# A change to a kernel

A Trainium2 kernel in raw Bass. Each change is traced through the code before it is run; then its result is given, and at the end why.

## The inputs

From the reference program:

~~~python
kernel_name = 'mk_flamingo_gated_d1_seqx_r2_5f55a1'
~~~

The reference program's inputs, by name, type and shape:

~~~text
x: float32 [8, 512, 512]
ctx_1024: float32 [8, 512, 512]
g_xattn: float32 [1]
g_ffn: float32 [1]
L0_xattn_wqg: float32 [512]
L0_xattn_bqg: float32 [512]
L0_xattn_wkg: float32 [512]
L0_xattn_bkg: float32 [512]
L0_xattn_wvg: float32 [512]
L0_xattn_bvg: float32 [512]
L0_xattn_wql: float32 [512]
L0_xattn_bql: float32 [512]
L0_xattn_wkl: float32 [512]
L0_xattn_bkl: float32 [512]
L0_xattn_wvl: float32 [512]
L0_xattn_bvl: float32 [512]
L0_xattn_wp: float32 [512]
L0_xattn_bp: float32 [512]
L0_ffn_w1: float32 [2048, 512]
L0_ffn_b1: float32 [2048]
L0_ffn_w2: float32 [512, 2048]
L0_ffn_b2: float32 [512]
~~~

## The kernel

This version passes the check below. Parts that the changes do not touch are left out, as marked.

~~~python
from contextlib import ExitStack
import concourse.bass as bass
from concourse import mybir
P = 128
F32 = mybir.dt.float32
BF16 = mybir.dt.bfloat16
I16 = mybir.dt.int16
ALU = mybir.AluOpType
ACT = mybir.ActivationFunctionType
AX = mybir.AxisListType
EPS = 1e-5
QP = 127.0
MIN_RANGE = 1e-6
MAGIC = 12582912.0
def gated_xattn_ffn(nc, x, ctx, ctxT, gates, cols, turned, b2, rows, blocks, w1T, w2T, out):
    B, N, D = x.shape
    HID = w1T.shape[1]
    NH = D // P
    NT = N // P
    KH = HID // P
    T = B * NT
    SCALE = float(D) ** -0.5
    PIECES = 8
    PW = NH * HID // PIECES
    SLOTS = 3
    CH = 4
    CW = KH // CH * N
    SPILLED = B - SLOTS
    MAXIMA = B * CH - 2 + 2 * KH // CH
    PAIR = 2 * P + 1
    assert (B, N, D, HID) == (8, 512, 512, 2048)
    x_v = x.rearrange("b (p i) d -> b p i d", i=NT)
    ctx_v = ctx.rearrange("b (p i) d -> b p i d", i=NT)
    out_v = out.rearrange("b (p i) d -> b p i d", i=NT)
    w1_v = w1T.rearrange("(k p) (a n) -> p k a n", p=P, a=PIECES // NH)
    w2_v = w2T.rearrange("(q k p) n -> q p k n", p=P, q=PIECES)
    spill = nc.dram_tensor("spilled_hidden", (SPILLED * CH, P, CW), F32, kind="Internal").ap()
    with ExitStack() as es:
        def sb(name, shape, dt):
            return es.enter_context(nc.sbuf_tensor(name, shape, dt))
        def sem(name):
            return es.enter_context(nc.semaphore(name))
        X = sb("X", [P, B, NT, D], F32)
        w1q = sb("w1q", [P, NH * HID], BF16)
        w2q = sb("w2q", [P, KH * D], BF16)
        ring = sb("ring", [P, SLOTS * CH, CW], F32)
        mid = sb("mid", [P, 3072], F32)
        ident = sb("ident", [P, P], F32)
        identb = sb("identb", [P, P], BF16)
        colv = sb("colv", [P, 9 * NH + KH], F32)
        tg = sb("tg", [P, 2], F32)
        st = sb("st", [P, NT, 6], F32)
        mv = sb("mv", [P, NT, 2], F32)
        ve1 = sb("ve1", [P, NT], F32)
        nmean1 = sb("nmean1", [P, NT], F32)
        rstd1 = sb("rstd1", [P, NT], F32)
        nmr1 = sb("nmr1", [P, NT], F32)
        half = sb("half", [P, T], F32)
        acol = sb("acol", [P, 65], F32)
        wp2 = sb("wp2", [P, 2 * NH], F32)
        nb = sb("nb", [P, 2 * NH], F32)
        Z = sb("Z", [P, 2 * NH], F32)
        rZ = sb("rZ", [P, 2 * NH], F32)
        rw = sb("rw", [P, 2 * NH], F32)
        ve2 = sb("ve2", [P, T], F32)
        sums = sb("sums", [P, T], F32)
        nmean = sb("nmean", [P, T], F32)
        ssq = sb("ssq", [P, T], F32)
        mxd = sb("mxd", [P, T], F32)
        rstd = sb("rstd", [P, T], F32)
        recs = sb("recs", [P, T], F32)
        hmax = sb("hmax", [P, MAXIMA], F32)
        bias1 = sb("bias1", [P, KH], F32)
        sc = sb("sc", [P, 24], F32)
        (W1MAX, W1ALL, SW1, ISW1, W2MAX, W2ALL, SW2, ISW2, XMAX, XALL, XROOT, SX, ISX, S1,
         HMAX, HALL, SH, ISH, S2) = (sc[:, i:i + 1] for i in range(19))
        w1max, w2max4 = hmax[:, 0:4 * NH], hmax[:, 4 * NH:4 * NH + CH]
        flat = ring[:, :, :].rearrange("p c n -> p (c n)")
        place = [0]
        def cut(n):
            place[0] += n
            assert place[0] <= 2 * CH * CW
            return flat[:, place[0] - n:place[0]]
# ... lines 84 to 86 left out
        RUNS = NT * NH // 2 - 1
# ... lines 88 to 106 left out
        bpt = mid[:, 1536:2048]
        S_sb = mid[:, 2048:3072].rearrange("p (j e) -> p j e", e=P)
        xqT = mid[:, :].bitcast(BF16).rearrange("p (s k n) -> p s k n", s=SLOTS, k=NH)
        b2t = mid[:, 0:512]
        ring16 = ring[:, :, :].bitcast(I16)
        hq = w1q[:, :].rearrange("p (c k n) -> p c k n", c=CH, n=N)
        hq16 = w1q[:, :].bitcast(I16).rearrange("p (c k n) -> p c k n", c=CH, n=N)
        WQ, BQ, WV, BV = \
            [[colv[:, (4 * g + c) * NH:(4 * g + c + 1) * NH] for g in range(2)] for c in range(4)]
        WP = colv[:, 8 * NH:9 * NH]
        B1 = colv[:, 9 * NH:9 * NH + KH]
        PS = es.enter_context(nc.psum_tensor("PS", [P, 8, 512], F32))
# ... lines 119 to 125 left out
        OUT_BANK = [0, 1, 6, 7]
        def spread(bank):
            return PS[:, bank, 0:P]
        H_BANK = [0, 1, 2, 3, 6, 7]
        def hidden_bank(s, h):
            return H_BANK[(KH * s + h) % len(H_BANK)]
# ... lines 132 to 166 left out
        w2_step, w2y_done, w2q_done = (sem(n) for n in ("w2_step", "w2y_done", "w2q_done"))
        xs_step, xs_pow, scales = (sem(n) for n in ("xs_step", "xs_pow", "scales"))
        y_done, xq_done, xT_done, xqT_done = (sem(n) for n in ("y_done", "xq_done", "xT_done", "xqT_done"))
        h_done, gelu_done, hm_done = (sem(n) for n in ("h_done", "gelu_done", "hm_done"))
        spilled = [sem(f"spilled{s}") for s in range(SLOTS)]
        back_in = [[sem(f"back_in{s}_{c}") for c in range(CH)] for s in range(SLOTS)]
        hs_step, hscale = sem("hs_step"), sem("hscale")
        b2_done, xb_done, hy_done, hq_done = (sem(n) for n in ("b2_done", "xb_done", "hy_done", "hq_done"))
        hq_used = [sem(f"hq_used{c}") for c in range(CH - 1)]
        product_done = sem("product_done")
        hq_half = sem("hq_half")
        out_done, stored = sem("out_done"), sem("stored")
        def keys(b, i, a, h):
            return k_sb[b % 2][:, i, a, h * (P + 1):h * (P + 1) + P]
        def key_tile(b, i):
            k = k_sb[b % 2][:, i]
            return bass.AP(tensor=k.tensor, offset=k.offset, ap=[k.ap[0], [PAIR, NH // 2], [P + 1, 2], [1, P]])
        def key_loads(b):
            return 48 * (b // 2) + 48
        def loads(b):
            return 16 * (b // 2) + 16
        def wait(eng, semaphore, n):
            if n > 0:
                eng.wait_ge(semaphore, n)
        def groups(eng, body):
            for g in range(B):
                body(g, g % SLOTS, g // SLOTS, g == B - 1)
        def positions(eng, body):
            for p in range(B):
                body(p, (p + SPILLED) % B, (p + SPILLED) % SLOTS, p // SLOTS, p % 2)
        def out_parts(p, i):
            return [(0, D // 2), (D // 2, D // 2)] if isinstance(p, int) and (p, i) == (B - 1, NT - 1) else [(0, D)]
        block = es.enter_context(nc.Block())
        @block.sync
        def _(sp):
            def load_x(b):
                sp.dma_start(X[:, b, :, :], x_v[b]).then_inc(x_in[b], 16)
            def load_k(b):
                wait(sp, ks_step, 3 * (b - 1))
                wait(sp, g_done, b - 1)
                k, c = k_flat[b % 2], ctx_v[b].rearrange("p i d -> p (i d)")
                sp.dma_start(k[:, P + 1:P + 1 + RUNS * PAIR].rearrange("p (r e) -> p r e", e=PAIR)[:, :, 0:2 * P],
                             c[:, P:P + RUNS * 2 * P].rearrange("p (r e) -> p r e", e=2 * P)).then_inc(k_in[b % 2], 16)
                sp.dma_start(keys(b, 0, 0, 0), c[:, 0:P]).then_inc(k_in[b % 2], 16)
                sp.dma_start(keys(b, NT - 1, NH // 2 - 1, 1), c[:, NT * D - P:NT * D]).then_inc(k_in[b % 2], 16)
            def load_cT(b):
                wait(sp, o_done, 4 * (b - 1))
                sp.dma_start(cT_sb[b % 2], ctxT[b]).then_inc(cT_in[b % 2], 16)
            def load_w1(k):
                sp.dma_start(w_stage.rearrange("p (k a n) -> p k a n", k=NH, n=PW)[:, k], w1_v[:, k]).then_inc(w1_in[k], 16)
# ... lines 217 to 246 left out
            for g in range(SPILLED):
                for c in range(CH):
                    sp.wait_ge(gelu_done, KH * g + (c + 1) * KH // CH + len(H_BANK))
                    sp.dma_start(spill[g * CH + c], ring[:, (g % SLOTS) * CH + c, :]).then_inc(spilled[g % SLOTS], 16)
            for p in range(B):
                if p + SLOTS < B:
                    g, s = (p + SLOTS + SPILLED) % B, (p + SPILLED) % SLOTS
                    for c in range(CH):
                        sp.wait_ge(hq_done, KH * p + (c + 1) * KH // CH)
                        if p == 0 and c == 0:
                            for n in range(SLOTS):
                                sp.wait_ge(spilled[n], 16 * CH * len(range(n, SPILLED, SLOTS)) + 1)
                        sp.dma_start(ring[:, s * CH + c, :], spill[g * CH + c]).then_inc(back_in[s][c], 16)
                if p >= 1:
                    g = (p - 1 + SPILLED) % B
                    sp.wait_ge(out_done, NT * (p + 2))
                    sp.dma_start(out_v[g], X[:, g, :, :]).then_inc(stored, 16)
            g = (B - 1 + SPILLED) % B
            parts = [(i, a, n) for i in range(NT) for a, n in out_parts(B - 1, i)]
            for m, (i, a, n) in enumerate(parts):
                sp.wait_ge(out_done, NT * (B + 1) + m + 1)
                sp.dma_start(out_v[g, :, i, a:a + n], X[:, g, i, a:a + n]).then_inc(stored, 16)
            sp.wait_ge(stored, 16 * (B - 1 + len(parts)))
        @block.gpsimd
        def _(pool):
            for semaphore in [xqT_done, hm_done, product_done] + spilled + hq_used + [a for c in back_in for a in c]:
                pool.sem_inc(semaphore, 1)
            nc.gpsimd.memset(ident[:, :], 0.0).then_inc(zeroed, 1)
            nc.gpsimd.memset(half[:, :], -0.5).then_inc(consts, 1)
            nc.gpsimd.memset(sel, 0.0).then_inc(zeroed, 1)
            nc.gpsimd.memset(first_row, 0.0).then_inc(zeroed, 1)
            nc.gpsimd.memset(ones, 1.0).then_inc(ones_ready, 1)
            for s in range(2):
                nc.gpsimd.memset(k_sb[s][:, :, :, P:P + 1], 1.0).then_inc(consts, 1)
            pool.wait_ge(zeroed, 3)
            nc.gpsimd.affine_select(out=ident[:, :], in_=ident[:, :], compare_op=ALU.not_equal, fill=1.0, base=0,
                                    pattern=[[-1, P]], channel_multiplier=1).then_inc(ident_ready, 1)
            for g in range(2):
                nc.gpsimd.memset(sel[:, 32 * g + NH:32 * g + 2 * NH], 1.0).then_inc(consts, 1)
            for h in range(NH):
                pool.wait_ge(consts, 5 + h)
# ... lines 288 to 305 left out
            def key_rows(b):
                pool.wait_ge(kc_done, b - 1)
                nc.gpsimd.tensor_tensor(Rh[0:64, :], Rh[0:64, :], rowc[0:64, :], ALU.mult).then_inc(rh_done, 1)
# ... lines 309 to 333 left out
            for b in range(-2, B + 1):
# ... lines 335 to 361 left out
                if 0 <= b < B - 2:
                    weighted(b + 1)
            pool.wait_ge(xs_step, 4)
            nc.gpsimd.tensor_tensor(XROOT, XALL, half[:, 0:1], ALU.pow).then_inc(xs_pow, 1)
            pool.wait_ge(w2_step, 8)
            pool.wait_ge(mxd_done, B)
            for n, q in enumerate(range(CH)):
                w = w_stage[:, q * CW:(q + 1) * CW]
                nc.gpsimd.tensor_scalar(w, w, ISW2, MAGIC, ALU.mult, ALU.add).then_inc(w2y_done, 1)
                pool.wait_ge(w2y_done, n + 1)
                nc.gpsimd.tensor_scalar(w2q[:, q * CW:(q + 1) * CW], w, -MAGIC, 1.0,
                                        ALU.add, ALU.mult).then_inc(w2q_done, 1)
        @block.scalar
        def _(act):
            act.dma_start(row_vectors, rows).then_inc(rows_in, 16)
            act.dma_start(colv[:, :], cols).then_inc(cols_in, 16)
            act.dma_start(tg[:, :], gates.to_broadcast([P, 2])).then_inc(gates_in, 16)
            act.dma_start(acol[:, :], turned).then_inc(blocks_in, 16)
            act.dma_start(rowc[0:64, :], blocks).then_inc(blocks_in, 16)
            act.wait_ge(gates_in, 16)
            nc.scalar.activation(tg[:, :], tg[:, :], ACT.Tanh).then_inc(tanh_ready, 1)
            def squares(b, tiles):
                out = q_sb[0].rearrange("p i h d -> p i (h d)") if b == B - 1 else sq_sb
# ... lines 385 to 405 left out
            def key_copy(b):
                act.wait_ge(sk_done, b + 1)
                act.wait_ge(r_done, b)
                nc.scalar.activation(Rh[0:64, :], psK, ACT.Identity, scale=1.0, bias=acol[0:64, 64:65]).then_inc(kc_done, 1)
            def left_rows(b):
                act.wait_ge(aT_done, b + 1)
                wait(act, r_done, b)
                nc.scalar.activation(L_sb[0:64, :], psA, ACT.Copy).then_inc(L_done, 1)
# ... lines 414 to 476 left out
            for k in (1, 3):
                nc.scalar.activation(ring16[:, 3, k * N:(k + 1) * N], PS[:, 2 + k, :], ACT.Copy,
                                     scale=ISX).then_inc(ya_done, 1)
            act.wait_ge(scales, 1)
            def group(g, s, turn, last):
                act.wait_ge(spilled[s], 16 * CH * turn + 1)
                for h in range(KH):
                    c = h // (KH // CH)
                    if h == 0:
                        act.wait_ge(hm_done, turn * (CH * SLOTS) + 1)
                    if g == 1 and h == KH // 2:
                        act.wait_ge(xT_done, 3)
                    if g == 2 and h % (KH // CH) == 0:
                        act.wait_ge(w2q_done, c + 1)
                    act.wait_ge(h_done, KH * g + h + 1)
                    nc.scalar.activation(ring[:, s * CH + c, (h % CH) * N:(h % CH + 1) * N], PS[:, hidden_bank(s, h), :], ACT.Gelu,
                                         scale=S1, bias=bias1[:, h:h + 1]).then_inc(gelu_done, 1)
            groups(act, group)
            act.wait_ge(h_done, KH * B)
            act.dma_start(b2t, b2.to_broadcast([P, D])).then_inc(b2_in, 16)
            act.wait_ge(hscale, 1)
            for k in range(2 * KH // CH):
                c, n = k // (KH // CH), k % (KH // CH)
                a = N // 2 if k == 0 else 0
                nc.scalar.activation(hq16[:, c, n, a:N], ring[:, (SPILLED % SLOTS) * CH + c, n * N + a:(n + 1) * N],
                                     ACT.Copy, scale=ISH).then_inc(hy_done, 1)
            def chunk(s, turn, c):
                act.wait_ge(back_in[s][c], 16 * turn + 1)
                nc.scalar.activation(ring16[:, s * CH + c, 0:CW], ring[:, s * CH + c, :], ACT.Copy,
                                     scale=ISH).then_inc(hy_done, KH // CH)
            def position(p, g, s, turn, par):
                for c in range(2 if p == 0 else 1, CH):
                    chunk(s, turn, c)
                if not (isinstance(p, int) and p == B - 1):
                    n = (s + 1) % SLOTS
                    chunk(n, turn + (1 if n == SPILLED % SLOTS else 0), 0)
            positions(act, position)
        @block.vector
        def _(dve):
            V = nc.vector
            dve.sem_inc(out_done, 2 * NT)
            def normalise(b):
                dve.wait_ge(nmr_done, b + 1)
                for i in (2, 3):
                    V.tensor_scalar(q_sb[b % 2][:, i].rearrange("p h d -> p (h d)"), X[:, b, i, :], rstd1[:, i:i + 1],
                                    nmr1[:, i:i + 1], ALU.mult, ALU.add).then_inc(q_done, 1)
            def tile_statistics(b, tiles):
                for i in tiles:
# ... lines 525 to 535 left out
            def statistics(b):
                tile_statistics(b, range(NT))
                joined_statistics(b)
# ... lines 539 to 565 left out
            def largest_square(b):
                dve.wait_ge(sq_done, 4 * b + 4)
                V.tensor_reduce(mxd[:, 4 * b:4 * b + 4], sq_sb, AX.X, ALU.max).then_inc(mxd_done, 1)
# ... lines 569 to 587 left out
            def w2_max(k):
                dve.wait_ge(w2_in[k // 2], 16 * PIECES // 2)
                V.tensor_reduce(w2max4[:, k:k + 1], w_stage[:, k * CW:(k + 1) * CW], AX.X, ALU.max,
                                apply_absolute_value=True).then_inc(w2_step, 1)
            def reciprocals(b):
                dve.wait_ge(exp_done, 8 * b + 8)
                wait(dve, rw_done, b)
                V.reciprocal(rZ[:, :], Z[:, :]).then_inc(rz_done, 1)
# ... lines 596 to 702 left out
            dve.wait_ge(mxd_done, B)
            dve.wait_ge(xs_step, 1)
            V.tensor_tensor(mxd[:, T - 4:T], mxd[:, T - 4:T], recs[:, T - 4:T], ALU.mult).then_inc(xs_step, 1)
            dve.wait_ge(early_step, 2)
            dve.wait_ge(xs_step, 2)
            V.tensor_reduce(XMAX, mxd[:, :], AX.X, ALU.max).then_inc(xs_step, 1)
            dve.wait_ge(x_all, 1)
            V.tensor_reduce(XALL, spread(0), AX.X, ALU.max).then_inc(xs_step, 1)
            dve.wait_ge(xs_pow, 1)
            dve.wait_ge(rstd_done, B)
            V.tensor_scalar(ISX, XROOT, QP, QP / MIN_RANGE, ALU.mult, ALU.min).then_inc(xs_step, 1)
            dve.wait_ge(xs_step, 5)
            def x_scale():
                V.reciprocal(SX, ISX).then_inc(xs_step, 1)
                dve.wait_ge(xs_step, 6)
                V.tensor_tensor(S1, SX, SW1, ALU.mult).then_inc(xs_step, 1)
                dve.wait_ge(xs_step, 7)
                V.tensor_scalar(bias1[:, :], B1, S1, None, ALU.mult).then_inc(scales, 1)
            def quantise_first():
                yt = ring16[:, 3, 0:NH * N].rearrange("p (k n) -> p k n", k=NH)
                def shifted(k):
                    V.tensor_scalar(yt[:, k], PS[:, 2 + k, :], ISX, None, ALU.mult).then_inc(y_done, 2)
                def integers(k):
                    if k % 2 == 0:
                        dve.wait_ge(y_done, k + 2)
                    else:
                        dve.wait_ge(ya_done, (k + 1) // 2)
                    V.tensor_copy(xqT[:, 0, k], yt[:, k]).then_inc(x0_done, 1)
                dve.wait_ge(xT_done, 1)
                dve.wait_ge(o_done, 4 * B)
                shifted(0)
                integers(0)
                shifted(2)
                for k in range(1, NH):
                    integers(k)
# ... lines 738 to 755 left out
            def evacuate(g, s):
                dve.wait_ge(xT_done, g + 1)
                for n in range(2):
                    V.tensor_copy(xqT[:, s, 2 * n:2 * n + 2], psX[:, 2 * n:2 * n + 2]).then_inc(xqT_done, 1)
# ... lines 760 to 800 left out
            dve.wait_ge(hm_done, MAXIMA + 1)
            V.tensor_reduce(HMAX, hmax[:, :], AX.X, ALU.max).then_inc(hs_step, 1)
            dve.wait_ge(h_all, 1)
            V.tensor_reduce(HALL, spread(5), AX.X, ALU.max).then_inc(hs_step, 1)
            dve.wait_ge(hs_step, 2)
            V.tensor_scalar(SH, HALL, MIN_RANGE, 1.0 / QP, ALU.max, ALU.mult).then_inc(hs_step, 1)
            dve.wait_ge(hs_step, 3)
            V.reciprocal(ISH, SH).then_inc(hscale, 1)
            def finish(p, g, par):
                dve.wait_ge(xb_done, 2 * p + 2)
                for i in range(NT):
                    for m, (a, n) in enumerate(out_parts(p, i)):
                        dve.wait_ge(product_done, NT * p + i + m + 2)
                        xi = X[:, g, i, a:a + n]
                        V.scalar_tensor_tensor(xi, PS[:, par * NT + i if m == 0 else (1 - par) * NT, a:a + n], S2, xi,
                                               ALU.mult, ALU.add).then_inc(out_done, 1)
            def chunk(p, s, c):
                dve.wait_ge(hy_done, KH * p + (c + 1) * KH // CH)
                if c < CH - 1:
                    dve.wait_ge(hq_used[c], p + 1)
                else:
                    dve.wait_ge(product_done, NT * p + 1)
                V.tensor_copy(hq[:, c].rearrange("p k n -> p (k n)"), ring16[:, s * CH + c, 0:CW]).then_inc(hq_done, KH // CH)
            dve.wait_ge(hscale, 1)
            V.tensor_scalar(hq16[:, 0, 0, 0:N // 2], ring[:, (SPILLED % SLOTS) * CH, 0:N // 2], ISH, None,
                            ALU.mult).then_inc(hq_half, 1)
            dve.wait_ge(hq_half, 1)
            V.tensor_copy(hq[:, 0, 0, 0:N // 2], hq16[:, 0, 0, 0:N // 2]).then_inc(hq_half, 1)
            V.scalar_tensor_tensor(S2, SH, SW2, tg[:, 1:2], ALU.mult, ALU.mult).then_inc(hs_step, 1)
            for k in range(2 * KH // CH):
                c, n = k // (KH // CH), k % (KH // CH)
                a = N // 2 if k == 0 else 0
                dve.wait_ge(hy_done, k + 1)
                V.tensor_copy(hq[:, c, n, a:N], hq16[:, c, n, a:N]).then_inc(hq_done, 1)
            for c in range(2, CH - 1):
                chunk(0, SPILLED % SLOTS, c)
            dve.wait_ge(hs_step, 4)
            dve.wait_ge(b2_in, 16)
            V.tensor_scalar(b2t, b2t, S2, None, ALU.mult).then_inc(b2_done, 1)
            def add_bias(g, half):
                xg = X[:, g, 2 * half:2 * half + 2, :]
                V.tensor_tensor(xg, xg, b2t.rearrange("p (i d) -> p i d", i=1).to_broadcast([P, 2, D]),
                                ALU.add).then_inc(xb_done, 1)
            def position(p, g, s, turn, par):
                chunk(p, s, CH - 1)
                if not (isinstance(p, int) and p == B - 1):
                    for c in range(CH - 1):
                        if c < 2:
                            add_bias(g, c)
                        chunk(p + 1, (s + 1) % SLOTS, c)
                else:
                    add_bias(g, 0)
                    add_bias(g, 1)
                finish(p, g, par)
            dve.wait_ge(b2_done, 1)
            positions(dve, position)
        @block.tensor
        def _(pe):
            def keep_warm(n, bank=2):
                for _ in range(n):
                    nc.tensor.matmul(PS[:, bank, 0:P], ident[:, :], ident[:, :], start=True, stop=True)
            def across(bank, column):
                return nc.tensor.transpose(spread(bank), column.to_broadcast([P, P]), ident[:, :])
            def gram(b):
# ... lines 865 to 875 left out
            def key_sums(b):
                wait(pe, s_done, 8 * b)
                pe.wait_ge(ks_step, 3 * b + 3)
                nc.tensor.matmul(psK, sel, ksum.rearrange("p h e -> p (h e)"), start=True, stop=True).then_inc(sk_done, 1)
            def turn_columns(b):
                pe.wait_ge(a_done, b + 1)
                nc.tensor.transpose(psA, acol[:, 0:64], ident[:, :]).then_inc(aT_done, 1)
# ... lines 883 to 994 left out
            def group(g, s, turn, last):
                for h in range(KH):
                    if g == 1 and h == 1:
                        pe.wait_ge(xqT_done, 3)
                        pe.wait_ge(w2_step, 5)
                        across(4, W2MAX).then_inc(w2_all, 1)
                    if h == (KH // 2 if g == 0 else KH // 4 if g == 1 else 3 * KH // 4) and not last:
                        if g == 1:
                            pe.wait_ge(w2_step, 6)
                        transposes(g + 1, (s + 1) % SLOTS)
                    pe.wait_ge(gelu_done, KH * g + h + 1)
                    for k in range(NH):
                        if h == 0 and g == 0:
# ... lines 1008 to 1010 left out
                        mm = nc.tensor.matmul(PS[:, hidden_bank(s, h), :], w1v[:, k, h * P:(h + 1) * P], xqT[:, s, k, :],
                                              start=(k == 0), stop=(k == NH - 1))
                    mm.then_inc(h_done, 1)
            groups(pe, group)
            w2v = w2q[:, :].rearrange("p (k n) -> p k n", k=KH)
            pe.wait_ge(w2q_done, 4)
            for k in range(KH // CH):
                pe.wait_ge(gelu_done, KH * B - KH // CH + k + 1 + len(H_BANK))
                keep_warm(1, 4)
            pe.wait_ge(hm_done, MAXIMA)
            keep_warm(1, 4)
            pe.wait_ge(hs_step, 1)
            across(5, HMAX).then_inc(h_all, 1)
            keep_warm(4, 4)
            pe.wait_ge(hscale, 1)
            keep_warm(3, 4)
            def position(p, g, s, turn, par):
                pe.wait_ge(out_done, NT * (p + 1))
                for c in range(CH):
                    pairs = [(k, i) for k in range(KH // CH) for i in range(NT)]
                    if c == CH - 1:
                        pairs = [(k, i) for i in range(NT) for k in range(KH // CH)]
                    for k, i in pairs:
                        kk = c * (KH // CH) + k
                        if p == 0 and kk == 0 and i == 0:
                            pe.wait_ge(hq_half, 2)
                        elif p == 0 and kk == 0 and i == NT // 2:
                            pe.wait_ge(hq_done, 1)
                        elif i == 0:
                            pe.wait_ge(hq_done, KH * p + kk + 1)
                        n = out_parts(p, i)[0][1]
                        mm = nc.tensor.matmul(PS[:, par * NT + i, 0:n], hq[:, c, k, i * P:(i + 1) * P], w2v[:, kk, 0:n],
                                              start=(kk == 0), stop=(kk == KH - 1))
                        if kk == KH - 1:
                            mm.then_inc(product_done, 1)
                    if c < CH - 1:
                        mm.then_inc(hq_used[c], 1)
                for a, n in out_parts(p, NT - 1)[1:]:
                    pe.wait_ge(out_done, NT * (p + 1) + 1)
                    for kk in range(KH):
                        mm = nc.tensor.matmul(PS[:, (1 - par) * NT, a:a + n],
                                              hq[:, kk // (KH // CH), kk % (KH // CH), (NT - 1) * P:NT * P],
                                              w2v[:, kk, a:a + n], start=(kk == 0), stop=(kk == KH - 1))
                    mm.then_inc(product_done, 1)
            positions(pe, position)
_OUT = ((8, 512, 512), "float32")
def kernel(**inputs):
    import numpy as np
    import concourse.bacc as bacc
    from concourse import mybir as mb
    from concourse.bass_utils import run_bass_kernel_spmd as run
    v = {n: np.asarray(a) for n, a in inputs.items()}
    B, N, D = v["x"].shape
    NH = D // P
    def vec(n):
        return v["L0_xattn_" + n]
    def col(a):
        return a.reshape(-1, P).T
    def blocks():
        m = np.zeros((2, 32, D), np.float32)
        for g, c in enumerate("gl"):
            for r, n in enumerate(("bk", "wk", "bk")):
                for h in range(NH):
                    m[g, NH * r + h, h * P:(h + 1) * P] = vec(n + c)[h * P:(h + 1) * P]
        return m.reshape(64, D)
    def turned():
        m = np.zeros((P, 65), np.float32)
        for g, c in enumerate("gl"):
            for r in (1, 2):
                m[:, 32 * g + NH * r:32 * g + NH * r + NH] = col(vec("bq" + c))
            m[32 * g:32 * g + NH, 64] = 1.0
            m[32 * g + 2 * NH:32 * g + 3 * NH, 64] = N
        return m
    arrays = {
        "x": v["x"],
        "ctx": v["ctx_1024"],
        "ctxT": v["ctx_1024"].reshape(B, P, N // P, NH, P).transpose(0, 4, 3, 2, 1),
        "gates": np.concatenate([v["g_xattn"], v["g_ffn"]]).reshape(1, 2),
        "cols": np.concatenate([col(vec(n)) for n in ("wqg", "bqg", "wvg", "bvg", "wql", "bql", "wvl", "bvl", "wp")]
                               + [col(v["L0_ffn_b1"])], axis=1),
        "turned": turned(),
        "b2": v["L0_ffn_b2"].reshape(1, D),
        "rows": np.concatenate([vec("wkg"), vec("wkl"), vec("bp")]).reshape(1, 3 * D),
        "blocks": blocks(),
        "w1T": v["L0_ffn_w1"].T,
        "w2T": v["L0_ffn_w2"].T,
    }
    arrays = {f"in_{n}": np.ascontiguousarray(a) for n, a in arrays.items()}
    nc = bacc.Bacc("TRN2", target_bir_lowering=False, num_devices=1)
    args = [nc.dram_tensor(n, a.shape, mb.dt.from_np(a.dtype), kind="ExternalInput").ap() for n, a in arrays.items()]
    args.append(nc.dram_tensor("out_0", _OUT[0], mb.dt.from_np(np.dtype(_OUT[1])), kind="ExternalOutput").ap())
    gated_xattn_ffn(nc, *args)
    r = run(nc, [arrays], core_ids=[0])
    return r.results[0]["out_0"]
~~~

## The check

Each version is built for the chip and then run in the instruction-level simulator with its race detector on. The run must end, and the outputs must be finite and agree with the reference within bounds. A version can fail by a data race, a semaphore race, a deadlock, NaN or inf, wrong values, a read of memory that it has not written, or a refusal by the build. The simulator fills memory that was never written with NaN and refuses most reads of bytes that still belong to an earlier tile. The race detector takes semaphore waits and drains, with what follows from them, as order. Queue order serves between TensorE's matmuls and transposes, except in the row-tile case below; on another engine it does not order a compute instruction's write after an earlier compute instruction's read, whatever the distance. It also counts as data races, when nothing orders them, two engines on one PSUM bank and 32-partition quadrant, reads included; two matmuls from different row tiles of one tiling mode into one bank and quadrant; and two Pool instructions in which different Q7 cores both read or both write the same 16 partitions, the cores being counted from each operand's start partition. A wait on an engine's compute instruction covers its earlier compute instructions. Most reads of SBUF or PSUM bytes last written under another tensor's name are refused, padding included.

## Change 1, to the kernel above

~~~diff
--- before.py
+++ after.py
@@ -4,6 +4,7 @@
 P = 128
 F32 = mybir.dt.float32
 BF16 = mybir.dt.bfloat16
+F16 = mybir.dt.float16
 I16 = mybir.dt.int16
 ALU = mybir.AluOpType
 ACT = mybir.ActivationFunctionType
@@ -28,6 +29,9 @@
     SPILLED = B - SLOTS
     MAXIMA = B * CH - 2 + 2 * KH // CH
     PAIR = 2 * P + 1
+    PLAIN = 2
+    HK = KH // 2
+    HN = N // 2
     assert (B, N, D, HID) == (8, 512, 512, 2048)
     x_v = x.rearrange("b (p i) d -> b p i d", i=NT)
     ctx_v = ctx.rearrange("b (p i) d -> b p i d", i=NT)
@@ -42,38 +46,31 @@
             return es.enter_context(nc.semaphore(name))
         X = sb("X", [P, B, NT, D], F32)
         w1q = sb("w1q", [P, NH * HID], BF16)
-        w2q = sb("w2q", [P, KH * D], BF16)
+        w2q = sb("w2q", [P, KH * D], F16)
         ring = sb("ring", [P, SLOTS * CH, CW], F32)
         mid = sb("mid", [P, 3072], F32)
         ident = sb("ident", [P, P], F32)
-        identb = sb("identb", [P, P], BF16)
-        colv = sb("colv", [P, 9 * NH + KH], F32)
+        small = sb("small", [P, 528], F32)
+        taken = [0]
+        def part(n):
+            taken[0] += n
+            assert taken[0] <= 528
+            return small[:, taken[0] - n:taken[0]]
+        identb = part(P // 2).bitcast(BF16)
+        colv = part(9 * NH + KH)
+        acol = part(65)
+        st = part(NT * 6).rearrange("p (i e) -> p i e", e=6)
+        mv = part(NT * 2).rearrange("p (i e) -> p i e", e=2)
+        ve1, nmean1, rstd1, nmr1 = (part(NT) for _ in range(4))
+        wp2, nb, Z, rZ, rw = (part(2 * NH) for _ in range(5))
+        half, ve2, sums, nmean, ssq, mxd, rstd, recs = (part(T) for _ in range(8))
+        b2t = small[:, 0:D]
         tg = sb("tg", [P, 2], F32)
-        st = sb("st", [P, NT, 6], F32)
-        mv = sb("mv", [P, NT, 2], F32)
-        ve1 = sb("ve1", [P, NT], F32)
-        nmean1 = sb("nmean1", [P, NT], F32)
-        rstd1 = sb("rstd1", [P, NT], F32)
-        nmr1 = sb("nmr1", [P, NT], F32)
-        half = sb("half", [P, T], F32)
-        acol = sb("acol", [P, 65], F32)
-        wp2 = sb("wp2", [P, 2 * NH], F32)
-        nb = sb("nb", [P, 2 * NH], F32)
-        Z = sb("Z", [P, 2 * NH], F32)
-        rZ = sb("rZ", [P, 2 * NH], F32)
-        rw = sb("rw", [P, 2 * NH], F32)
-        ve2 = sb("ve2", [P, T], F32)
-        sums = sb("sums", [P, T], F32)
-        nmean = sb("nmean", [P, T], F32)
-        ssq = sb("ssq", [P, T], F32)
-        mxd = sb("mxd", [P, T], F32)
-        rstd = sb("rstd", [P, T], F32)
-        recs = sb("recs", [P, T], F32)
         hmax = sb("hmax", [P, MAXIMA], F32)
         bias1 = sb("bias1", [P, KH], F32)
         sc = sb("sc", [P, 24], F32)
-        (W1MAX, W1ALL, SW1, ISW1, W2MAX, W2ALL, SW2, ISW2, XMAX, XALL, XROOT, SX, ISX, S1,
-         HMAX, HALL, SH, ISH, S2) = (sc[:, i:i + 1] for i in range(19))
+        (W1MAX, W1ALL, SW1, ISW1, W2MAX, W2ALL, SW2, ISW2, XMAX, XALL, XROOT, SX, ISX, SC1,
+         HMAX, HALL, SH, ISH, SC2) = (sc[:, i:i + 1] for i in range(19))
         w1max, w2max4 = hmax[:, 0:4 * NH], hmax[:, 4 * NH:4 * NH + CH]
         flat = ring[:, :, :].rearrange("p c n -> p (c n)")
         place = [0]
@@ -107,9 +104,14 @@
         bpt = mid[:, 1536:2048]
         S_sb = mid[:, 2048:3072].rearrange("p (j e) -> p j e", e=P)
         xqT = mid[:, :].bitcast(BF16).rearrange("p (s k n) -> p s k n", s=SLOTS, k=NH)
-        b2t = mid[:, 0:512]
         ring16 = ring[:, :, :].bitcast(I16)
-        hq = w1q[:, :].rearrange("p (c k n) -> p c k n", c=CH, n=N)
+        hq = w1q[:, :].bitcast(F16).rearrange("p (c k n) -> p c k n", c=CH, n=N)
+        blocks_h = w1q[:, :].bitcast(F16).rearrange("p (c k n) -> p c k n", c=CH, n=HN)
+        blocks_r = ring[:, :, :].bitcast(F16)
+        blocks_w = mid[:, :].bitcast(F16).rearrange("p (s k n) -> p s k n", s=SLOTS, n=HN)
+        w2v = w2q[:, :].rearrange("p (k n) -> p k n", k=KH)
+        B11, B12, B21, B22 = (w2v[:, HK * r:HK * r + HK, HN * c:HN * c + HN] for r in range(2) for c in range(2))
+        T1, T2, T3, T4 = B12, blocks_w[:, 0], blocks_w[:, 2], blocks_w[:, 1]
         hq16 = w1q[:, :].bitcast(I16).rearrange("p (c k n) -> p c k n", c=CH, n=N)
         WQ, BQ, WV, BV = \
             [[colv[:, (4 * g + c) * NH:(4 * g + c + 1) * NH] for g in range(2)] for c in range(4)]
@@ -175,6 +177,9 @@
         hq_used = [sem(f"hq_used{c}") for c in range(CH - 1)]
         product_done = sem("product_done")
         hq_half = sem("hq_half")
+        weight_sums, t1_done, multiplied, added = (sem(n) for n in ("weight_sums", "t1_done", "multiplied", "added"))
+        a11_done, a12_done, a22_done, s1_done, s2_done, s3_done, s4_done = (sem(n) for n in
+            ("a11_done", "a12_done", "a22_done", "s1_done", "s2_done", "s3_done", "s4_done"))
         out_done, stored = sem("out_done"), sem("stored")
         def keys(b, i, a, h):
             return k_sb[b % 2][:, i, a, h * (P + 1):h * (P + 1) + P]
@@ -194,8 +199,37 @@
         def positions(eng, body):
             for p in range(B):
                 body(p, (p + SPILLED) % B, (p + SPILLED) % SLOTS, p // SLOTS, p % 2)
-        def out_parts(p, i):
-            return [(0, D // 2), (D // 2, D // 2)] if isinstance(p, int) and (p, i) == (B - 1, NT - 1) else [(0, D)]
+        def place_of(p):
+            return (p + SPILLED) % B, (p + SPILLED) % SLOTS
+        def numbers(p, rows, k):
+            y = ring16[:, place_of(p)[1] * CH + 2 * k:place_of(p)[1] * CH + 2 * k + 2, 0:CW]
+            return y.rearrange("p c (k n) -> p c k n", n=N)[:, :, :, HN * rows:HN * rows + HN]
+        def own(p, c):
+            return blocks_r[:, place_of(p)[1] * CH + c, CW:2 * CW].rearrange("p (k n) -> p k n", n=HN)
+        def split(operand):
+            return operand.rearrange("p (c k) n -> p c k n", c=2)
+        def A11(p):
+            return own(p, 0)
+        def S1(p):
+            return own(p, 1)
+        def S2(p):
+            return own(p, 2)
+        def A12(p):
+            return own(p, 3)
+        def S4(p):
+            return blocks_h[:, 0]
+        def S3(p):
+            return blocks_h[:, 1 + 2 * (p % 2)]
+        def A22(p):
+            return blocks_h[:, 2]
+        def bank_of(p, n):
+            return (3 * (p - PLAIN) + n) % 8
+        def order(p):
+            first = [(p, 1), (p, 5)] + ([(p - 1, 4)] if p > PLAIN else []) + [(p, 6), (p, 2)]
+            return first + ([(p, 3), (p, 7)] if p < B - 1 else [(p, 7), (p, 3), (p, 4)])
+        TURN = {product: n + 1 for n, product in enumerate(m for p in range(PLAIN, B) for m in order(p))}
+        def count(p):
+            return p - PLAIN + 1
         block = es.enter_context(nc.Block())
         @block.sync
         def _(sp):
@@ -249,24 +283,43 @@
                     sp.wait_ge(gelu_done, KH * g + (c + 1) * KH // CH + len(H_BANK))
                     sp.dma_start(spill[g * CH + c], ring[:, (g % SLOTS) * CH + c, :]).then_inc(spilled[g % SLOTS], 16)
             for p in range(B):
+                g = (p - 1 + SPILLED) % B
+                if p > PLAIN:
+                    sp.wait_ge(added, TURN[p - 1, 4])
+                    sp.dma_start(out_v[g], X[:, g, :, :]).then_inc(stored, 16)
                 if p + SLOTS < B:
-                    g, s = (p + SLOTS + SPILLED) % B, (p + SPILLED) % SLOTS
                     for c in range(CH):
-                        sp.wait_ge(hq_done, KH * p + (c + 1) * KH // CH)
+                        if p < PLAIN:
+                            sp.wait_ge(hq_done, KH * p + (c + 1) * KH // CH)
+                        elif c == 0:
+                            sp.wait_ge(s2_done, count(p))
+                            sp.wait_ge(s3_done, count(p))
+                            sp.wait_ge(multiplied, TURN[p, 1])
+                        elif c == 1:
+                            sp.wait_ge(multiplied, TURN[p, 5])
+                        elif c == 2:
+                            sp.wait_ge(a22_done, count(p))
+                            sp.wait_ge(s4_done, count(p))
+                            sp.wait_ge(multiplied, TURN[p, 6])
+                        else:
+                            sp.wait_ge(multiplied, TURN[p, 2])
                         if p == 0 and c == 0:
                             for n in range(SLOTS):
                                 sp.wait_ge(spilled[n], 16 * CH * len(range(n, SPILLED, SLOTS)) + 1)
-                        sp.dma_start(ring[:, s * CH + c, :], spill[g * CH + c]).then_inc(back_in[s][c], 16)
-                if p >= 1:
-                    g = (p - 1 + SPILLED) % B
+                        sp.dma_start(ring[:, place_of(p)[1] * CH + c, :],
+                                     spill[place_of(p + SLOTS)[0] * CH + c]).then_inc(back_in[place_of(p)[1]][c], 16)
+                if 1 <= p <= PLAIN:
                     sp.wait_ge(out_done, NT * (p + 2))
                     sp.dma_start(out_v[g], X[:, g, :, :]).then_inc(stored, 16)
-            g = (B - 1 + SPILLED) % B
-            parts = [(i, a, n) for i in range(NT) for a, n in out_parts(B - 1, i)]
-            for m, (i, a, n) in enumerate(parts):
-                sp.wait_ge(out_done, NT * (B + 1) + m + 1)
-                sp.dma_start(out_v[g, :, i, a:a + n], X[:, g, i, a:a + n]).then_inc(stored, 16)
-            sp.wait_ge(stored, 16 * (B - 1 + len(parts)))
+            g = place_of(B - 1)[0]
+            sp.wait_ge(added, TURN[B - 1, 7])
+            sp.dma_start(out_v[g, :, 2:4, HN:D], X[:, g, 2:4, HN:D]).then_inc(stored, 16)
+            sp.wait_ge(added, TURN[B - 1, 3])
+            sp.dma_start(out_v[g, :, 0:2, :], X[:, g, 0:2, :]).then_inc(stored, 16)
+            for j in range(2):
+                sp.wait_ge(added, TURN[B - 1, 4] + j)
+                sp.dma_start(out_v[g, :, 2 + j, 0:HN], X[:, g, 2 + j, 0:HN]).then_inc(stored, 16)
+            sp.wait_ge(stored, 16 * (B - 1 + 4))
         @block.gpsimd
         def _(pool):
             for semaphore in [xqT_done, hm_done, product_done] + spilled + hq_used + [a for c in back_in for a in c]:
@@ -371,6 +424,38 @@
                 pool.wait_ge(w2y_done, n + 1)
                 nc.gpsimd.tensor_scalar(w2q[:, q * CW:(q + 1) * CW], w, -MAGIC, 1.0,
                                         ALU.add, ALU.mult).then_inc(w2q_done, 1)
+            pool.wait_ge(w2q_done, CH)
+            pool.wait_ge(h_done, KH * (B - 2))
+            nc.gpsimd.tensor_tensor(T3, B22, B12, ALU.subtract).then_inc(weight_sums, 1)
+            pool.wait_ge(weight_sums, 1)
+            pool.wait_ge(h_done, KH * (B - 1))
+            nc.gpsimd.tensor_tensor(T2, T3, B11, ALU.add).then_inc(weight_sums, 1)
+            pool.wait_ge(weight_sums, 2)
+            pool.wait_ge(h_done, KH * B)
+            nc.gpsimd.tensor_tensor(T4, B21, T2, ALU.subtract).then_inc(weight_sums, 1)
+            def add_bias(p):
+                for n in range(2):
+                    xg = X[:, place_of(p)[0], 2 * n:2 * n + 2, :]
+                    nc.gpsimd.tensor_tensor(xg, xg, b2t.rearrange("p (i d) -> p i d", i=1).to_broadcast([P, 2, D]),
+                                            ALU.add).then_inc(xb_done, 1)
+            def plain_a12(p):
+                pool.wait_ge(hy_done, KH * p + KH)
+                nc.gpsimd.tensor_copy(split(A12(p)), numbers(p, 0, 1)).then_inc(a12_done, 1)
+            def plain_a22(p):
+                if p == PLAIN:
+                    pool.wait_ge(hq_used[2], PLAIN + 1)
+                else:
+                    pool.wait_ge(multiplied, TURN[p - 1, 4])
+                nc.gpsimd.tensor_copy(split(A22(p)), numbers(p, 1, 1)).then_inc(a22_done, 1)
+            pool.wait_ge(b2_done, 1)
+            for p in range(PLAIN):
+                add_bias(p)
+            add_bias(PLAIN)
+            for p in range(PLAIN, B):
+                plain_a12(p)
+                if p + 1 < B:
+                    add_bias(p + 1)
+                plain_a22(p)
         @block.scalar
         def _(act):
             act.dma_start(row_vectors, rows).then_inc(rows_in, 16)
@@ -490,7 +575,7 @@
                         act.wait_ge(w2q_done, c + 1)
                     act.wait_ge(h_done, KH * g + h + 1)
                     nc.scalar.activation(ring[:, s * CH + c, (h % CH) * N:(h % CH + 1) * N], PS[:, hidden_bank(s, h), :], ACT.Gelu,
-                                         scale=S1, bias=bias1[:, h:h + 1]).then_inc(gelu_done, 1)
+                                         scale=SC1, bias=bias1[:, h:h + 1]).then_inc(gelu_done, 1)
             groups(act, group)
             act.wait_ge(h_done, KH * B)
             act.dma_start(b2t, b2.to_broadcast([P, D])).then_inc(b2_in, 16)
@@ -507,7 +592,7 @@
             def position(p, g, s, turn, par):
                 for c in range(2 if p == 0 else 1, CH):
                     chunk(s, turn, c)
-                if not (isinstance(p, int) and p == B - 1):
+                if p < B - 1:
                     n = (s + 1) % SLOTS
                     chunk(n, turn + (1 if n == SPILLED % SLOTS else 0), 0)
             positions(act, position)
@@ -715,9 +800,9 @@
             def x_scale():
                 V.reciprocal(SX, ISX).then_inc(xs_step, 1)
                 dve.wait_ge(xs_step, 6)
-                V.tensor_tensor(S1, SX, SW1, ALU.mult).then_inc(xs_step, 1)
+                V.tensor_tensor(SC1, SX, SW1, ALU.mult).then_inc(xs_step, 1)
                 dve.wait_ge(xs_step, 7)
-                V.tensor_scalar(bias1[:, :], B1, S1, None, ALU.mult).then_inc(scales, 1)
+                V.tensor_scalar(bias1[:, :], B1, SC1, None, ALU.mult).then_inc(scales, 1)
             def quantise_first():
                 yt = ring16[:, 3, 0:NH * N].rearrange("p (k n) -> p k n", k=NH)
                 def shifted(k):
@@ -809,11 +894,9 @@
             def finish(p, g, par):
                 dve.wait_ge(xb_done, 2 * p + 2)
                 for i in range(NT):
-                    for m, (a, n) in enumerate(out_parts(p, i)):
-                        dve.wait_ge(product_done, NT * p + i + m + 2)
-                        xi = X[:, g, i, a:a + n]
-                        V.scalar_tensor_tensor(xi, PS[:, par * NT + i if m == 0 else (1 - par) * NT, a:a + n], S2, xi,
-                                               ALU.mult, ALU.add).then_inc(out_done, 1)
+                    dve.wait_ge(product_done, NT * p + i + 2)
+                    xi = X[:, g, i, :]
+                    V.scalar_tensor_tensor(xi, PS[:, par * NT + i, :], SC2, xi, ALU.mult, ALU.add).then_inc(out_done, 1)
             def chunk(p, s, c):
                 dve.wait_ge(hy_done, KH * p + (c + 1) * KH // CH)
                 if c < CH - 1:
@@ -826,7 +909,7 @@
                             ALU.mult).then_inc(hq_half, 1)
             dve.wait_ge(hq_half, 1)
             V.tensor_copy(hq[:, 0, 0, 0:N // 2], hq16[:, 0, 0, 0:N // 2]).then_inc(hq_half, 1)
-            V.scalar_tensor_tensor(S2, SH, SW2, tg[:, 1:2], ALU.mult, ALU.mult).then_inc(hs_step, 1)
+            V.scalar_tensor_tensor(SC2, SH, SW2, tg[:, 1:2], ALU.mult, ALU.mult).then_inc(hs_step, 1)
             for k in range(2 * KH // CH):
                 c, n = k // (KH // CH), k % (KH // CH)
                 a = N // 2 if k == 0 else 0
@@ -836,23 +919,80 @@
                 chunk(0, SPILLED % SLOTS, c)
             dve.wait_ge(hs_step, 4)
             dve.wait_ge(b2_in, 16)
-            V.tensor_scalar(b2t, b2t, S2, None, ALU.mult).then_inc(b2_done, 1)
-            def add_bias(g, half):
-                xg = X[:, g, 2 * half:2 * half + 2, :]
-                V.tensor_tensor(xg, xg, b2t.rearrange("p (i d) -> p i d", i=1).to_broadcast([P, 2, D]),
-                                ALU.add).then_inc(xb_done, 1)
+            V.tensor_scalar(b2t, b2t, SC2, None, ALU.mult).then_inc(b2_done, 1)
+            def plain_a11(p):
+                dve.wait_ge(hy_done, KH * p + KH // 2)
+                V.tensor_copy(split(A11(p)), numbers(p, 0, 0)).then_inc(a11_done, 1)
+            def first_sum(p):
+                dve.wait_ge(hy_done, KH * p + KH)
+                V.tensor_tensor(split(S1(p)), numbers(p, 1, 0), numbers(p, 1, 1), ALU.add).then_inc(s1_done, 1)
+            def second_sum(p):
+                dve.wait_ge(s1_done, count(p))
+                V.tensor_tensor(split(S2(p)), split(S1(p)), numbers(p, 0, 0), ALU.subtract).then_inc(s2_done, 1)
+            def third_sum(p):
+                if p == PLAIN:
+                    dve.wait_ge(hq_used[1], PLAIN + 1)
+                elif p == PLAIN + 1:
+                    dve.wait_ge(product_done, NT * PLAIN + 1)
+                else:
+                    dve.wait_ge(multiplied, TURN[p - 2, 7])
+                V.tensor_tensor(split(S3(p)), numbers(p, 0, 0), numbers(p, 1, 0), ALU.subtract).then_inc(s3_done, 1)
+            def fourth_sum(p):
+                dve.wait_ge(s2_done, count(p))
+                if p == PLAIN:
+                    dve.wait_ge(hq_used[0], PLAIN + 1)
+                else:
+                    dve.wait_ge(multiplied, TURN[p - 1, 3])
+                V.tensor_tensor(split(S4(p)), numbers(p, 0, 1), split(S2(p)), ALU.subtract).then_inc(s4_done, 1)
+            def quarter(p, product, bank, rows, cols):
+                g = place_of(p)[0]
+                if product == 1:
+                    dve.wait_ge(xb_done, 2 * p + 2)
+                if product in (2, 3, 7):
+                    dve.wait_ge(added, TURN[p, {2: 1, 3: 6, 7: 5}[product]])
+                dve.wait_ge(multiplied, TURN[p, product])
+                x = X[:, g, 2 * rows:2 * rows + 2, HN * cols:HN * cols + HN]
+                V.scalar_tensor_tensor(x, PS[:, bank_of(p, bank), :].rearrange("p (j n) -> p j n", j=2), SC2, x,
+                                       ALU.mult, ALU.add).then_inc(added, 1)
             def position(p, g, s, turn, par):
-                chunk(p, s, CH - 1)
-                if not (isinstance(p, int) and p == B - 1):
-                    for c in range(CH - 1):
-                        if c < 2:
-                            add_bias(g, c)
-                        chunk(p + 1, (s + 1) % SLOTS, c)
+                n = p + 1
+                if p < PLAIN:
+                    chunk(p, s, CH - 1)
+                    if n < PLAIN:
+                        for c in range(CH - 1):
+                            chunk(n, (s + 1) % SLOTS, c)
+                    else:
+                        plain_a11(n)
+                        dve.wait_ge(weight_sums, 2)
+                        dve.wait_ge(hq_used[1], PLAIN + 1)
+                        V.tensor_tensor(T1, B12, B11, ALU.subtract).then_inc(t1_done, 1)
+                        first_sum(n)
+                        second_sum(n)
+                    finish(p, g, par)
+                    return
+                quarter(p, 1, 0, 0, 0)
+                fourth_sum(p)
+                quarter(p, 5, 2, 1, 1)
+                third_sum(p)
+                if p > PLAIN:
+                    quarter(p - 1, 4, 0, 1, 0)
+                quarter(p, 6, 0, 0, 1)
+                if n < B:
+                    plain_a11(n)
+                    quarter(p, 2, 1, 0, 0)
+                    first_sum(n)
+                    quarter(p, 3, 2, 0, 1)
+                    second_sum(n)
+                    quarter(p, 7, 0, 1, 1)
                 else:
-                    add_bias(g, 0)
-                    add_bias(g, 1)
-                finish(p, g, par)
-            dve.wait_ge(b2_done, 1)
+                    quarter(p, 2, 1, 0, 0)
+                    quarter(p, 7, 0, 1, 1)
+                    quarter(p, 3, 2, 0, 1)
+                    for j in range(2):
+                        dve.wait_ge(multiplied, TURN[p, 4] + j)
+                        x = X[:, g, 2 + j, 0:HN]
+                        V.scalar_tensor_tensor(x, PS[:, bank_of(p, 0), j * HN:j * HN + HN], SC2, x,
+                                               ALU.mult, ALU.add).then_inc(added, 1)
             positions(dve, position)
         @block.tensor
         def _(pe):
@@ -1012,7 +1152,6 @@
                                               start=(k == 0), stop=(k == NH - 1))
                     mm.then_inc(h_done, 1)
             groups(pe, group)
-            w2v = w2q[:, :].rearrange("p (k n) -> p k n", k=KH)
             pe.wait_ge(w2q_done, 4)
             for k in range(KH // CH):
                 pe.wait_ge(gelu_done, KH * B - KH // CH + k + 1 + len(H_BANK))
@@ -1024,7 +1163,7 @@
             keep_warm(4, 4)
             pe.wait_ge(hscale, 1)
             keep_warm(3, 4)
-            def position(p, g, s, turn, par):
+            def plain(p, par):
                 pe.wait_ge(out_done, NT * (p + 1))
                 for c in range(CH):
                     pairs = [(k, i) for k in range(KH // CH) for i in range(NT)]
@@ -1038,20 +1177,61 @@
                             pe.wait_ge(hq_done, 1)
                         elif i == 0:
                             pe.wait_ge(hq_done, KH * p + kk + 1)
-                        n = out_parts(p, i)[0][1]
-                        mm = nc.tensor.matmul(PS[:, par * NT + i, 0:n], hq[:, c, k, i * P:(i + 1) * P], w2v[:, kk, 0:n],
+                        mm = nc.tensor.matmul(PS[:, par * NT + i, :], hq[:, c, k, i * P:(i + 1) * P], w2v[:, kk, :],
                                               start=(kk == 0), stop=(kk == KH - 1))
                         if kk == KH - 1:
                             mm.then_inc(product_done, 1)
                     if c < CH - 1:
                         mm.then_inc(hq_used[c], 1)
-                for a, n in out_parts(p, NT - 1)[1:]:
-                    pe.wait_ge(out_done, NT * (p + 1) + 1)
-                    for kk in range(KH):
-                        mm = nc.tensor.matmul(PS[:, (1 - par) * NT, a:a + n],
-                                              hq[:, kk // (KH // CH), kk % (KH // CH), (NT - 1) * P:NT * P],
-                                              w2v[:, kk, a:a + n], start=(kk == 0), stop=(kk == KH - 1))
-                    mm.then_inc(product_done, 1)
+            def product(p, bank, left, right, start):
+                for j in range(2):
+                    for k in range(HK):
+                        mm = nc.tensor.matmul(PS[:, bank_of(p, bank), j * HN:j * HN + HN], left[:, k, j * P:(j + 1) * P],
+                                              right[:, k, :], start=(start and j == k == 0),
+                                              stop=(k == HK - 1), skip_group_check=True)
+                    if (p, j) == (B - 1, 0) and right is T4:
+                        mm.then_inc(multiplied, 1)
+                mm.then_inc(multiplied, 1)
+            def product_4(p):
+                pe.wait_ge(weight_sums, 3)
+                pe.wait_ge(a22_done, count(p))
+                pe.wait_ge(added, TURN[p, 7])
+                product(p, 0, A22(p), T4, False)
+            def product_3(p):
+                pe.wait_ge(s4_done, count(p))
+                pe.wait_ge(added, TURN[p, 5])
+                product(p, 2, S4(p), B22, False)
+            def product_7(p):
+                pe.wait_ge(s3_done, count(p))
+                pe.wait_ge(added, TURN[p, 6])
+                product(p, 0, S3(p), T3, False)
+            def position(p, g, s, turn, par):
+                if p < PLAIN:
+                    plain(p, par)
+                    return
+                if p < PLAIN + 2:
+                    pe.wait_ge(out_done, NT * (p + 1))
+                else:
+                    pe.wait_ge(added, TURN[p - 2, 4])
+                pe.wait_ge(a11_done, count(p))
+                product(p, 0, A11(p), B11, True)
+                pe.wait_ge(t1_done, 1)
+                pe.wait_ge(s1_done, count(p))
+                product(p, 2, S1(p), T1, True)
+                if p > PLAIN:
+                    product_4(p - 1)
+                pe.wait_ge(s2_done, count(p))
+                pe.wait_ge(added, TURN[p, 1])
+                product(p, 0, S2(p), T2, False)
+                pe.wait_ge(a12_done, count(p))
+                product(p, 1, A12(p), B21, True)
+                if p < B - 1:
+                    product_3(p)
+                    product_7(p)
+                else:
+                    product_7(p)
+                    product_3(p)
+                    product_4(p)
             positions(pe, position)
 _OUT = ((8, 512, 512), "float32")
 def kernel(**inputs):
~~~

### Trace

1. Inventory, in diff order.
 - Constants: F16, PLAIN=2, HK=8, HN=256.
 - `w2q` becomes F16. Small tensors move into `small` [128, 528], with `b2t = small[:, 0:512]`. S1/S2 scalars become SC1/SC2.
 - Views: `blocks_h` on `w1q`, `blocks_r` on `ring`, `blocks_w` on `mid`; quarters B11..B22; T1..T4.
 - Eleven semaphores; helpers `numbers`, `own`, `bank_of`, `order`, `TURN`.
 - SP: reload waits and stores. Pool: weight sums, bias, A12, A22. ACT: rename. DVE: sums and `quarter`. PE: seven products per position from p=2.

2. Space. X 65536, w1q 16384, w2q 16384, ring 98304, mid 12288: 208896 bytes. Others: ident 512, small 2112, tg 8, hmax 38*4=152, bias1 64, sc 96: 2944. The sum, 211840, is under about 208 KiB. `part` totals 64+52+65+24+8+16+40+256=525, so the assert holds.

3. Does `b2t` overwrite something live? It covers identb, colv, acol and most of the statistics. The DMA follows `act.wait_ge(h_done, KH * B)`. B1 was read before `scales`, which ACT waited on; `half` was read before `xs_pow`, waited on by DVE before that. PE's last matmuls follow its transposes and its waits on DVE's `xqT_done`, so earlier DVE reads are ordered; its gelu waits cover ACT's. `tg`, `hmax`, `sc` and `ident` stay separate. The printed later lines read none of the overlaid parts, and all bytes carry the name `small`.

4. Shapes. `ring16` chunk bytes 0:CW hold int16 [4,512]; `own` takes F16 elements 2048:4096, the second half of the same chunk, viewed [8,256]. `numbers` is [128,2,4,256], strides 4096, 512, 1: three free dims, and `split` matches. The Trainium skill calls a two-tensor layout three 3-D patterns and counts partitions apart as active channels, so three free dims fit. `blocks_h` is 4*8*256=8192 elements; `blocks_w` is 3*8*256=6144. Both fit.

5. Algebra. S1=A21+A22, S2=S1-A11, S3=A11-A21, S4=A12-S2; T1=B12-B11, T3=B22-B12, T2=T3+B11, T4=B21-T2. Bank 0 gathers P1, P1+P6, +P7, +P4; bank 2 gathers P5, +P3; bank 1 P2. Then x00=P1+P2, x01=(P1+P6)+(P5+P3), x11=P5+(P1+P6+P7), x10=P1+P6+P7+P4 with the sign of T4 turned. This is Winograd's form exactly. Operands stay within 508, exact in F16; sums accumulate in fp32 and rounding is small.

6. PSUM bits. `start=(start and j == k == 0)`: the first matmul clears the whole bank over all quadrants; j=1, k=0 finds bits clear and overwrites, as the PSUM page states. Later products with start False find bits set and add. DVE reads in between do not change bits.

7. Orders. `order(2)` is 1,5,6,2,3,7, giving TURN 1..6. `order(3)` is 1,5,(2,4),6,2,3,7: 7..13, so TURN[2,4]=9. The last order is 1,5,(6,4),6,2,7,3,4. Total 6+4*7+8=42, with (7,4)=42 and one extra increment to 43. PE issues this sequence; DVE's `quarter` calls follow it, including q4(p-1) after q5, and 7 before 3 at p=7. The split increment occurs only for (7, j=0) with T4. `multiplied` comes from PE alone and `added` from DVE alone.

8. Banks. p=2: 0,1,2; p=3: 3,4,5; p=4: 6,7,0; p=5: 1,2,3; p=6: 4,5,6; p=7: 7,0,1. p=2 waits out_done 12 (8 initial plus finish(0)), freeing 0..3. p=3 waits 16, freeing 4..7. p=4 reuses 0 after `added` TURN[2,4]; p=5 reuses 3 after TURN[3,4]; p=7 reuses 1 after TURN[5,4]. Within a position P6 waits added 1, P3 waits 5, P7 waits 6, P4 waits 7. No PE write meets a DVE read of the same bank.

9. Could T1 overwrite B12 too soon? B12 is kk 0..7, right half, read by the plain chunks 0 and 1. DVE waits `hq_used[1]` 3 (1 initial plus two positions) and `weight_sums` 2, after Pool's read for T3. That write is ordered.

10. T3 sits in mid slot 2 (groups 2, 5), T2 in slot 0 (0, 3, 6), T4 in slot 1 (1, 4, 7). The h_done waits 96, 112, 128 mark the ends of groups 5, 6, 7. PE reaches T2 and T3 after t1_done, which follows weight_sums 2; P4 waits 3.

11. w1q reuse. S4 in chunk 0: hq_used[0] 3, then multiplied TURN[p-1,3]. S3(2) in chunk 1: hq_used[1] 3; S3(3) in chunk 3: product_done 9; later TURN[p-2,7]. A22 in chunk 2: hq_used[2] 3, then TURN[p-1,4]. Each wait names the last reader.

12. Ring. A11 waits hy_done KH*p+8, S1 and A12 KH*p+16, S2 waits s1_done: the ACT conversion of the containing chunk is over. Reloads: chunk 0 waits s2, s3, P1; chunk 1 P5; chunk 2 a22, s4, P6; chunk 3 P2. Pool's a22 wait covers a12; SP keeps the earlier waits. Every reader of numbers and of own blocks is covered.

13. X. Pool's bias follows b2_done, behind earlier DVE work, and its own w2q_done wait of 4. q1 waits xb_done 2p+2; the second touches of x00, x01, x11 wait `added` 1, 6, 5. Stores of p-1 wait TURN[p-1,4]. Final stores: x11 after 7, top rows after 3, the rest after 42 and 43. Count 7+4=11 stores, as waited.

14. Deadlock? DVE position 1: chunk 3 of p=1 is issued first, so PE can pass; hq_used[1] comes at its chunk 1. first_sum(2) needs hy_done 48; slot 1 is resident. Position 3 needs slot 0 data for p=4, reloaded after hq_done 32. Position 4 needs p=5's load, whose waits (P2(2), a22, s4) end in position 2. Position 6 needs p=7, loaded in SP's p=4 pass after TURN[3,4], in position 4. Pool's a22(p) waits P4(p-1) in PE position p, with a12(p) already issued. At the end P4(7) needs a22(7), after P4(6). No cycle appears.

15. Operand legality: Pool touches only SBUF; both matmul operands are F16; `quarter` has one PSUM input. S2 mixes F16 and int16 inputs; each converts to fp32 on read. Left-out lines (squares, transposes among them) use the moved tensors as slices; their text is not shown and no verdict rests on it.

16. Weighing: nothing found fails. The riskiest new access is T1 written in place over B12 while plain position 1 still runs; `dve.wait_ge(hq_used[1], PLAIN + 1)` closes it. The forecast is a pass, with residual doubt in builder checks on mixed types and bitcast slices.

Verdict before the run: it passes the check (chance of passing: 83 in 100).

### Result

The version failed with a data race.

~~~text
PsumBankConflict: PSUM bank conflict (core 0): DVE READ(PS) and the earlier PE WRITE(PS) both use PSUM bank 7, partitions 0-31, and nothing orders them: the earlier instruction is PE instruction #1943 and engine DVE is only synchronized with PE instructions through #1935.
Prior Instruction I-4867 :  PE Matmult out=[dt.float32@PS_set+3840:[[4096, 128], [1, 256]]] in=[dt.float16@mid_set+3840:[[6144, 128], [1, 256]], dt.float16@w1q_set+6016:[[8192, 128], [1, 128]]] start_tensor_calc=False stop_tensor_calc=True tile_size=(128, 128) tile_position=(0, 0)  update:S[multiplied]++1
Current Instruction I-2408 : DVE TensorScalarPtr wait:S[multiplied]>=42 out=[dt.float32@X_set+9216:[[16384, 128], [1, 256]]] in=[dt.float32@PS_set+3584:[[4096, 128], [1, 256]], dt.float32@sc_set+18:[[24, 128], [1, 1]], dt.float32@X_set+9216:[[16384, 128], [1, 256]]] op0=AluOpType.mult reverse0=False op1=AluOpType.add reverse1=False apply_transpose=False is_tensor_scalar_addr=False is_scalar_tensor_tensor=True is_tensor_tensor_scan=False negate_second_output=False  update:S[added]++1
~~~

## Trying a fix

DVE reads bank 7 while PE still writes it. `bank_of(7, 0)` is 15 % 8 = 7. In the last product 4, `if (p, j) == (B - 1, 0) and right is T4` raises `multiplied` to 42 after half j=0, at PE #1935. The eight matmuls of j=1 follow; #1943 is the last, k=7, writing at PS+3840 = 7*512 + 256. DVE's read at PS+3584 waits only for 42, from `TURN[p, 4] + j` with j=0. The columns are disjoint, but a PSUM conflict goes by bank and quadrant, as the Trainium skill's PSUM page states. The change's split epilogue set this off; step 8 passed over it. Both reads must follow the final increment, 43. Waiting there keeps the split adds and stores; another bank would break the accumulation in bank 7. The other products signal only once finished.

~~~diff
--- before.py
+++ after.py
@@ -990,5 +990,5 @@
                     quarter(p, 3, 2, 0, 1)
                     for j in range(2):
-                        dve.wait_ge(multiplied, TURN[p, 4] + j)
+                        dve.wait_ge(multiplied, TURN[p, 4] + 1)
                         x = X[:, g, 2 + j, 0:HN]
                         V.scalar_tensor_tensor(x, PS[:, bank_of(p, 0), j * HN:j * HN + HN], SC2, x,
~~~

Both final reads now wait for 43, which the last matmul of half j=1 supplies: 42 products plus one split increment. No PE write to bank 7 follows. PE waits on nothing that these reads produce, so no cycle appears, and `added` still reaches 42 and 43 for the two stores. Space and other counts are unchanged. The fault lay at the very end, so little should be hidden behind it; the output bounds remain the main doubt. Chance of passing: 92 in 100.

The patched version passed the check.

The pass confirms that holding both final reads until 43 removes the conflict; the patched version was not run on a chip. The patch cures the fault and gives up the overlap of the first half's add with the matmuls of j=1. Nothing waits for 42 any longer, so the split increment could go too, provided that both reads then wait for 42, the full count without it, and the last stores' waits on `added` stay as they are. "another bank would break the accumulation in bank 7" is too strong: a half kept in its own bank from product 1 on, with its own `start`, would accumulate correctly.

## Why change 1 failed

The deciding rule is the checker's: two engines on one PSUM bank and 32-partition quadrant conflict, reads included, whichever columns they use. A count that covers half of a product therefore frees a bank only if the other half is written elsewhere or waits for the read.

Before the change, `out_parts` sent the last tile's second half to `PS[:, (1 - par) * NT, a:a + n]`, bank 0, while the first half sat in bank 7.

The race matters on a chip too: the Trainium skill's PSUM page reports that a TensorE write against a VectorE read at the same time in one bank and quadrant raises `PSUM_COLLISION` and mostly gives the reader wrong data, disjoint columns included. This kernel was not run on a chip.

The trace in hindsight. Step 8 went wrong with "No PE write meets a DVE read of the same bank." It compared bank reuse between positions and between products, and took each product as complete when DVE reads it. Step 7 had already noted "The split increment occurs only for (7, j=0) with T4", which breaks that assumption, but no step asked what PE does after that increment.

Step 16's choice of T1 as the riskiest access was therefore misplaced. Step 4's "chunk bytes 0:CW" should say int16 elements, since 2048 of them fill 4096 bytes; its layout is otherwise right. The recounted space, `TURN` and `multiplied` totals hold, and the patched version leaves them as they are.

To carry over. When a change signals a product half-way so that another engine can start evacuating, check that the half still being written lies in a different PSUM bank (or quadrant), since disjoint columns of one bank still collide.
